# A change to a kernel

A Trainium2 kernel in Tile for eight cores. Each change is traced through the code before it is run; then its result is given, and at the end why.

## The inputs

From the reference program:

~~~python
kernel_name = 'mk_decoder_postln_d1_seqx_r4_422b66'
~~~

The reference program's inputs, by name, type and shape, before any split over the cores:

~~~text
x: bfloat16 [16, 128, 1024]
ctx_4096: bfloat16 [16, 128, 1024]
L0_attn_W_in: bfloat16 [4096, 1024]
L0_attn_conv_w: bfloat16 [2048, 4]
L0_attn_conv_b: bfloat16 [2048]
L0_attn_W_x: bfloat16 [96, 2048]
L0_attn_W_dt: bfloat16 [2048, 64]
L0_attn_b_dt: bfloat16 [2048]
L0_attn_A_log: bfloat16 [2048, 16]
L0_attn_D: bfloat16 [2048]
L0_attn_W_out: bfloat16 [1024, 2048]
L0_xattn_Wq: bfloat16 [512, 128]
L0_xattn_Wk: bfloat16 [512, 128]
L0_xattn_Wv: bfloat16 [512, 128]
L0_xattn_Wo: bfloat16 [128, 512]
L0_xattn_bo: bfloat16 [128]
L0_xattn_g: bfloat16 [1, 128, 1]
L0_ffn_router_w: bfloat16 [4, 1024]
L0_ffn_A: bfloat16 [4, 16, 1024]
L0_ffn_B: bfloat16 [4, 1024, 16]
~~~

## The kernel

This version passes the check below. Parts that the changes do not touch are left out, as marked.

~~~python
import contextlib
import math
import concourse.bass as bass
import concourse.tile as tile
from concourse import mybir
from concourse.masks import make_identity
from concourse.kernels.custom_comms.mesh import tile_mesh_allgather_device
BF = mybir.dt.bfloat16
F32 = mybir.dt.float32
ACT = mybir.ActivationFunctionType
ALU = mybir.AluOpType
AX = mybir.AxisListType
P = 128
H = 1024
DIN = 2048
KT = 16
N = 16
R = 64
NB = 2
HB = 8
def input_shard_spec():
    r = ("core_a", "core_b", "hbm")
    return {"x": (r, None, None), "ctx_4096": (r, None, None)}
def kernel(tc, ins, outs):
# ... lines 25 to 29 left out
    ):
        def st(shape, dt, name, tag=None, bufs=1):
            return cp.tile(shape, dt, name=name, tag=tag or name, bufs=bufs)
        def ps(tag, name, dt=F32, bufs=2):
            w = 512 if dt == F32 else 1024
            return pp.tile([P, w], dt, name=name, tag=tag, bufs=bufs)
        TAGS = {"pb": 2, "y": 1, "f": 1, "wo": 4}
# ... lines 37 to 40 left out
        def rps(which, name, dt=F32):
            lst, k = rot[which]
            rot[which][1] += 1
            t = lst[k % len(lst)]
            return ps(t, name, dt, TAGS[t])
        E = mybir.EngineType
# ... lines 47 to 50 left out
        WqT = st([P, 1, 512], BF, "WqT")
        WoT = st([P, 4, P], BF, "WoT")
        ctxTt = st([P, NB, HB, P], BF, "ctxTt")
        ctxT = [ctxTt[:, b] for b in range(NB)]
        wxT = st([P, KT, 96], BF, "wxT")
        ctx = st([P, NB, H], BF, "ctx")
        wv = st([P, 4, P], BF, "wv")
        smallw = st([16, 6 * P], BF, "smallw")
        alog = st([16, P, N], BF, "alog", "dB")
        wdt = st([P, KT, R], BF, "wdt")
        wdtT = st([R + 1, DIN], BF, "wdtT")
# ... lines 62 to 95 left out
        ident = st([P, P], BF, "ident")
# ... lines 97 to 109 left out
        hsel = st([P, 4, 8], BF, "hsel")
# ... lines 111 to 114 left out
        hselT = st([8, 512], BF, "hselT")
        nhselT = st([8, 512], BF, "nhselT")
# ... lines 117 to 120 left out
        NA = 2
# ... lines 122 to 127 left out
        kq = [(b, k, hf) for b in range(NB) for k in range(4) for hf in range(2)]
        def kmax():
            if kq:
                b, k, hf = kq.pop(0)
                pk = rps("pro", "kps")
                pe.matmul(pk[:], WkT[:, 0, k * P:(k + 1) * P], ctx[:, b, hf * 512:(hf + 1) * 512], start=True, stop=True)
                dve.tensor_reduce(mx2[:, b, k, hf:hf + 1], pk[:], AX.X, ALU.max)
        for _ in range(3):
            kmax()
        cvec = st([P, 6, KT], F32, "cvec")
        pt = rps("pro", "cvps", BF)
        for j in range(4):
            pe.transpose(pt[:, j * KT:(j + 1) * KT], smallw[:, 0:512].rearrange("k (p j) -> k j p", j=4)[:, j, :], ident[0:16, 0:16])
        for j in range(2):
            pe.transpose(pt[:, (4 + j) * KT:(5 + j) * KT], smallw[:, 512 + j * P:512 + (j + 1) * P], ident[0:16, 0:16])
        dve.tensor_copy(cvec[:].rearrange("p a b -> p (a b)"), pt[:, 0:6 * KT])
        for _ in range(3):
            kmax()
        nA = st([P, KT, N], F32, "nA")
        pt = rps("pro", "alps", BF)
        for n in range(N):
            pe.transpose(pt[:, n * KT:(n + 1) * KT], alog[:, :, n], ident[0:16, 0:16])
        act.activation(nA[:].rearrange("p k n -> p n k"), pt[:, 0:N * KT].rearrange("p (n k) -> p n k", n=N), ACT.Exp)
        act.preload_act_table_set("silu_and_others")
        for _ in range(2):
            kmax()
        u = st([P, KT, NB, P], BF, "u")
        cvd_t = st([P, 2, 2, 4, P], BF, "cvd_t", "gh")
        acc_t = st([P, 2, 2, NB, P], F32, "acc_t", "Cb")
        pssm = ps("y", "pssm", F32, 1)
        Dd = st([P, KT, P], BF, "Dd")
        convd = {}
        for s_ in range(1, 8, 2):
            if s_ == 5:
                pool.tensor_scalar(nA[:], nA[:], -1.0, None, ALU.mult)
            convd[s_] = cvd_t[:, (s_ // 2) % 2]
        def build_convd(s_):
            for j in range(2):
                for jj in range(4):
                    pool.tensor_scalar(convd[s_][:, j, jj, :], ident[:], cvec[:, jj, 2 * s_ + j:2 * s_ + j + 1], None, ALU.mult)
        build_convd(1)
        build_convd(3)
        def ssm_mm(kt):
            for b in range(NB):
                pe.matmul(pssm[:, b * 96:(b + 1) * 96], u[:, kt, b, :], wxT[:, kt, :], start=(kt == 0 and b == 0), stop=(kt == KT - 1), skip_group_check=True)
        def in_proj(s_):
            pi = rps("pro", "inps")
            for j in range(2):
                kt = 2 * s_ + j
                for hb in range(HB):
                    pe.matmul(pi[:, j * 256:(j + 1) * 256], win[kt // 4][:, hb, (kt % 4) * P:(kt % 4 + 1) * P], xT[:, hb, :], start=(hb == 0), stop=(hb == HB - 1))
            act.activation(xpads[s_ % 3][:, :, :, 3:], pi[:].rearrange("p (k b t) -> p k b t", k=2, b=NB), ACT.Copy)
        def conv(s_):
            xpad = xpads[s_ % 3]
            if s_ % 2:
                pc = rps("pro", "cvps2")
                for j in range(2):
                    for jj in range(4):
                        pe.matmul(pc[:, j * 256:(j + 1) * 256], convd[s_][:, j, jj, :], xpad[:, j, :, jj:jj + P], start=(jj == 0), stop=(jj == 3))
                srcs = [pc[:, j * 256:(j + 1) * 256].rearrange("p (b t) -> p b t", b=NB) for j in range(2)]
                if s_ + 4 < 8:
                    build_convd(s_ + 4)
            else:
                acc = acc_t[:, (s_ // 2) % 2]
                for j in range(2):
                    kt = 2 * s_ + j
                    dve.tensor_scalar(acc[:, j], xpad[:, j, :, 0:P], cvec[:, 0, kt:kt + 1], None, ALU.mult)
                    for jj in range(1, 4):
                        dve.scalar_tensor_tensor(acc[:, j], xpad[:, j, :, jj:jj + P], cvec[:, jj, kt:kt + 1], acc[:, j], ALU.mult, ALU.add)
                srcs = [acc[:, j] for j in range(2)]
            for j in range(2):
                kt = 2 * s_ + j
                act.activation(u[:, kt, :, :], srcs[j], ACT.Silu, bias=cvec[:, 4, kt:kt + 1])
        def wdt_tr(g4):
            pt = rps("pro", "wdtps", BF)
            for j in range(8):
                pe.transpose(pt[0:R, j * P:(j + 1) * P], wdt[:, g4 * 8 + j, :], ident[:])
            dve.tensor_copy(wdtT[0:R, g4 * 1024:(g4 + 1) * 1024], pt[0:R, :])
        for s_ in range(8):
            in_proj(s_)
            if s_ >= 1:
                conv(s_ - 1)
            kmax()
            if s_ >= 3:
                ssm_mm(2 * s_ - 6)
                ssm_mm(2 * s_ - 5)
        ssm_mm(10)
        ssm_mm(11)
        conv(7)
        act.preload_act_table_set("softplus")
        wdt_tr(0)
        ssm_mm(12)
        ssm_mm(13)
        wdt_tr(1)
        ssm_mm(14)
        ssm_mm(15)
        for kt in range(KT):
            pool.tensor_scalar(Dd[:, kt, :], ident[:], cvec[:, 5, kt:kt + 1], None, ALU.mult)
        ssm = st([P, NB, 96], F32, "ssm")
        dve.tensor_copy(ssm[:].rearrange("p b c -> p (b c)"), pssm[:, 0:192])
        sq = st([P, NB, 96], F32, "sq")
        dve.tensor_tensor(sq[:], ssm[:], ssm[:], ALU.mult)
        ssq = st([P, 3, NB], F32, "ssq")
        rms = st([P, 3, NB], F32, "rms")
        dve.tensor_reduce(ssq[:, 0, :], sq[:, :, 0:R], AX.X, ALU.add)
        dve.tensor_scalar(ssq[:, 0, :], ssq[:, 0, :], 1.0 / R, 1e-6, ALU.mult, ALU.add)
        pool.tensor_tensor(rms[:, 0, :], ssq[:, 0, :], c_mh[:, 0:2], ALU.pow)
        dve.tensor_reduce(ssq[:, 1:3, :].rearrange("p a b -> p b a"), sq[:, :, R:96].rearrange("p b (a n) -> p b a n", a=2), AX.X, ALU.add)
        dve.tensor_scalar(ssq[:, 1:3, :], ssq[:, 1:3, :], 1.0 / N, 1e-6, ALU.mult, ALU.add)
        pool.tensor_tensor(rms[:, 1:3, :].rearrange("p a b -> p (a b)"), ssq[:, 1:3, :].rearrange("p a b -> p (a b)"), c_mh[:, 0:4], ALU.pow)
        tsn = st([P, NB, R], BF, "tsn")
        Bf = st([P, NB, N], F32, "Bf")
        Cf = st([P, NB, N], BF, "Cf")
        for b in range(NB):
            dve.tensor_scalar(tsn[:, b, :], ssm[:, b, 0:R], rms[:, 0, b:b + 1], None, ALU.mult)
        pt = rps("pro", "tsps", BF)
        for b in range(NB):
            pe.transpose(pt[0:R, b * P:(b + 1) * P], tsn[:, b, :], ident[:])
        dve.tensor_copy(tsT[0:R, :, :].rearrange("p b t -> p (b t)"), pt[0:R, 0:256])
        for b in range(NB):
            dve.tensor_scalar(Cf[:, b, :], ssm[:, b, R + N:96], rms[:, 2, b:b + 1], None, ALU.mult)
        for b in range(NB):
            dve.tensor_scalar(Bf[:, b, :], ssm[:, b, R:R + N], rms[:, 1, b:b + 1], None, ALU.mult)
# ... lines 251 to 253 left out
        Cb = st([P, NB, N, P], BF, "Cb")
        dB = st([P, NB, N, P], BF, "dB")
        CT = st([32, P], BF, "CT")
        def dt_part(k2):
            pd = rps("pro", "dtps")
            for j in range(2):
                kt = 2 * k2 + j
                pe.matmul(pd[:, j * 256:(j + 1) * 256], wdtT[:, kt * P:(kt + 1) * P], tsT[:].rearrange("p b t -> p (b t)"), start=True, stop=True)
            act.activation(dt[:, 2 * k2:2 * k2 + 2, :, :].rearrange("p k b t -> p (k b t)"), pd[:], ACT.Softplus)
        def dtu_mul(k2, eng):
            eng.tensor_tensor(dtu[k2][:], dt[:, 2 * k2:2 * k2 + 2, :, :], u[:, 2 * k2:2 * k2 + 2, :, :], ALU.mult)
        def dtu_tr(k2, eng, which="fill"):
            pt = rps(which, "dtuTps", BF)
            for b in range(NB):
                for j in range(2):
                    pe.transpose(pt[:, (b * 2 + j) * P:(b * 2 + j + 1) * P], dtu[k2][:, j, b, :], ident[:])
            dtuT[k2] = st([P, NB, 256], BF, f"dtuT{k2}", "dtuT", 3)
            o, i = dtuT[k2][:], pt[:, 0:512].rearrange("p (b d) -> p b d", b=2)
            if eng is act:
                act.activation(o, i, ACT.Copy)
            else:
                eng.tensor_copy(o, i)
        def build_dB(b, q):
            for n in range(4 * q, 4 * q + 4):
                dve.tensor_scalar(dB[:, b, n, :], ident[:], Bf[:, b, n:n + 1], None, ALU.mult)
        def build_Cb(b, q, eng):
            pc = rps("fill", "cbps")
            for n in range(4):
                pe.matmul(pc[:, n * P:(n + 1) * P], onehot[:, b * N + 4 * q + n, :], CT[:], start=True, stop=True)
            o = Cb[:, b, 4 * q:4 * q + 4, :].rearrange("p n t -> p (n t)")
            if eng is act:
                act.activation(o, pc[:], ACT.Copy)
            else:
                eng.tensor_copy(o, pc[:])
        def do_a(kt, n):
            act.activation(a_buf[kt % NA][:, :, n, 1:P], dt[:, kt, :, 1:P], ACT.Exp, scale=nA[:, kt, n:n + 1])
        dt_part(0)
        pt = rps("pro", "CTps", BF)
        pe.transpose(pt[0:32, 0:P], Cf[:].rearrange("p b n -> p (b n)"), ident[:])
        build_dB(0, 0)
        dve.tensor_copy(CT[:], pt[0:32, 0:P])
        dtu_mul(0, dve)
        build_dB(0, 1)
        for k2 in range(1, 8):
            dt_part(k2)
            if k2 == 1:
                dtu_tr(0, dve)
            if k2 <= 3:
                dtu_mul(k2, pool)
        build_dB(1, 0)
        act.preload_act_table_set("exp_and_others")
        for n in range(4):
            do_a(0, n)
        build_Cb(0, 0, dve)
        build_Cb(0, 1, act)
        for n in range(4, 8):
            do_a(0, n)
        build_dB(1, 1)
        build_Cb(1, 0, dve)
        early = {
            0: [lambda: build_Cb(1, 1, act)],
            1: [lambda: build_dB(0, 2), lambda: build_Cb(0, 2, act)],
            2: [lambda: build_dB(0, 3), lambda: build_Cb(0, 3, act)],
            3: [lambda: build_dB(1, 2), lambda: build_Cb(1, 2, act), lambda: dtu_mul(4, dve)],
            4: [lambda: build_dB(1, 3), lambda: build_Cb(1, 3, act), lambda: dtu_mul(5, dve)],
            5: [lambda: dtu_mul(6, dve)],
            6: [lambda: dtu_mul(7, dve)],
        }
        gth = {}
        gh = st([P, KT, NB, P], BF, "gh")
        MT = [st([P, 4, P], BF, f"MT{b}") for b in range(NB)]
        W2 = st([P, 8, P], BF, "W2")
        rAT = st([P, HB, 68], BF, "rAT")
        BTt = st([P, H], BF, "BT", "wxT")
        BT = BTt[0:R, :]
# ... lines 329 to 338 left out
        for i in range(2):
            tr(out=woutT[i][:], in_=ins["L0_attn_W_out"][i * 512:(i + 1) * 512, :])
        def gate(k2):
            box = []
            def part(z):
                j, hh = z // 2, z % 2
                if z == 0:
                    box.append(rps("fill", "gtps"))
                pi = box[0]
                kt = 2 * k2 + j
                for hb in range(hh * 4, hh * 4 + 4):
                    pe.matmul(pi[:, j * 256:(j + 1) * 256], wing[kt // 4][:, hb, (kt % 4) * P:(kt % 4 + 1) * P], xT[:, hb, :], start=(hb == 0), stop=(hb == HB - 1))
                if z == 3:
                    act.activation(gh[:, 2 * k2:2 * k2 + 2, :, :].rearrange("p k b t -> p (k b t)"), pi[:], ACT.Copy, scale=0.5)
            return [lambda z=z: part(z) for z in range(4)]
        def gtanh(k2):
            gth[k2] = st([P, 512], BF, f"gth{k2}", "gth", 2)
            act.activation(gth[k2][:], gh[:, 2 * k2:2 * k2 + 2, :, :].rearrange("p k b t -> p (k b t)"), ACT.Tanh)
        def f_w2(o2_):
            pw = rps("fill", "w2ps")
            for k in range(4):
                pe.matmul(pw[:, k * P:(k + 1) * P], wv[o2_ * 64:o2_ * 64 + 64, k, :], WoT[o2_ * 64:o2_ * 64 + 64, k, :], start=True, stop=True)
            act.activation(W2[:].rearrange("p (k o) c -> p o k c", o=2)[:, o2_], pw[:].rearrange("p (k c) -> p k c", k=4), ACT.Copy)
        def f_misc():
            dve.tensor_scalar(gsc[:], gg[:], math.sqrt(128.0), None, ALU.mult)
            dve.tensor_tensor(bog[:], bo[:], gsc[:], ALU.mult)
            dve.tensor_copy(bof[:], bo[:])
            pt = rps("fill", "hselps", BF)
            for k in range(4):
                pe.transpose(pt[0:8, k * P:(k + 1) * P], hsel[:, k, :], ident[:])
            act.activation(hselT[:], pt[0:8, 0:512], ACT.Copy)
            act.activation(nhselT[:], pt[0:8, 0:512], ACT.Copy, scale=-1.0)
        def f_rA():
            pt = rps("fill", "rAps", BF)
            for hb in range(HB):
                pe.transpose(pt[:, hb * 68:(hb + 1) * 68], rA[0:68, hb * P:(hb + 1) * P], ident[0:68, 0:68])
            act.activation(rAT[:].rearrange("p a b -> p (a b)"), pt[:, 0:HB * 68], ACT.Copy)
        def f_BT():
            pt = rps("fill", "BTps", BF)
            for hb in range(HB):
                pe.transpose(pt[0:R, hb * P:(hb + 1) * P], Bn[:, hb, :, :].rearrange("p e r -> p (e r)"), ident[:])
            act.activation(BT, pt[0:R, :], ACT.Copy, scale=4.0)
        def ctx_items(b):
            mxb = st([P, 4], BF, f"mxb{b}")
            nmx = st([1, 512], BF, f"nmx{b}", "nmx", 1)
            kh = st([P, HB, 512], BF, f"kh{b}", "kh")
            G = st([P, 512], BF, f"G{b}", "G", 1)
            rks = st([P, 4], F32, f"rks{b}")
            def f0():
                dve.tensor_tensor(mxb[:], mx2[:, b, :, 0], mx2[:, b, :, 1], ALU.max)
                pt = rps("fill", "mxps", BF)
                for k in range(4):
                    pe.transpose(pt[0:1, k * P:(k + 1) * P], mxb[:, k:k + 1], ident[:])
                act.activation(nmx[:], pt[0:1, 0:512], ACT.Copy, scale=-1.0)
            def f1(t8):
                pk = rps("fill", "khps")
                pe.matmul(pk[:], ctx[:, b, t8 * P:(t8 + 1) * P], WkT[:, 0, :], start=True, stop=False)
                pe.matmul(pk[:], ones[0:1, :], nmx[:], start=False, stop=True)
                act.activation(kh[:, t8, :], pk[:], ACT.Exp)
            box = []
            def f2(hh):
                if hh == 0:
                    box.append(rps("fill", "gps"))
                for t8 in range(hh * 4, hh * 4 + 4):
                    pe.matmul(box[0][:], ctxT[b][:, t8, :], kh[:, t8, :], start=(t8 == 0), stop=(t8 == 7))
                if hh == 1:
                    act.activation(G[:], box[0][:], ACT.Copy)
            def f3():
                pks = rps("fill", "ksps")
                for k in range(4):
                    for t8 in range(8):
                        pe.matmul(pks[:, k:k + 1], kh[:, t8, k * P:(k + 1) * P], ones[:, 0:1], start=(t8 == 0), stop=(t8 == 7))
                dve.reciprocal(rks[:], pks[:, 0:4])
                dve.tensor_scalar(rks[:], rks[:], 64 ** -0.5, None, ALU.mult)
            def f4():
                pm = rps("fill", "mps")
                for h in range(8):
                    k, o = h // 2, (h % 2) * 64
                    pe.matmul(pm[o:o + 64, k * P:(k + 1) * P], G[:, h * 64:(h + 1) * 64], W2[:, h, :], start=True, stop=True)
                for k in range(4):
                    act.activation(MT[b][:, k, :], pm[:, k * P:(k + 1) * P], ACT.Copy, scale=rks[:, k:k + 1])
            return [f0] + [(lambda t8=t8: f1(t8)) for t8 in range(8)] + [lambda: f2(0), lambda: f2(1), f3, f4]
        ev = []
        for k2 in range(1, 8):
            ev.append((16 * k2 - 9 - (k2 > 4) * 4 * (k2 - 4), lambda k2=k2: dtu_tr(k2, act, "fill" if k2 < 5 else "f")))
        for k2 in range(8):
            for z, f in enumerate(gate(k2)):
                ev.append((3 + 7.5 * k2 + 1.8 * z, f))
            ev.append((16 * k2 + 10, lambda k2=k2: gtanh(k2)))
        misc = [lambda: f_w2(0), lambda: f_w2(1), f_misc] + ctx_items(0) + ctx_items(1) + [f_rA, f_BT]
        for i_, f in enumerate(misc):
            ev.append((7.5 + 1.8 * i_, f))
        ev.sort(key=lambda z: z[0])
        WO0 = 68
        yg = gh
        NU = KT * 8
        LAG = 5
        def unit(i):
            kt, w = i // 8, i % 8
            p, z = w // 2, w % 2
            hf, b = (p // 2, p % 2) if kt < KT - 1 else (p % 2, p // 2)
            return kt, hf, b, 2 * hf + z
        pbt, hct, wo = {}, {}, []
        ybank = ps("y", "ybank", F32, 1)
        xtok = st([P, NB, H], BF, "xtok", "ctx")
        def do_b(i):
            kt, hf, b, q = unit(i)
            pbt[i] = ps("pb", "pbps", F32, 2)
            pe.matmul(pbt[i][:], dtuT[kt // 2][:, b, (kt % 2) * P:(kt % 2 + 1) * P], dB[:, b, 4 * q:4 * q + 4, :], start=True, stop=True)
        hbox = []
        def do_scan(i):
            kt, hf, b, q = unit(i)
            if i % 2 == 0:
                hbox.append(st([P, 1024], BF, "h", "h", 3))
            h = hbox[-1]
            z = i % 2
# ... lines 455 to 464 left out
        def ycols(kt, b):
            return (kt % 2) * 256 + b * P
        def do_nsum(i):
            kt, hf, b, q = unit(i)
            if i % 8 == 0:
                c = ycols(kt, 0)
                pe.matmul(ybank[:, c:c + 256], Dd[:, kt, :], u[:, kt, :, :], start=True, stop=False, skip_group_check=True)
            hc = hct.pop(i)
            c = ycols(kt, b)
            for n in range(4):
                pe.matmul(ybank[:, c:c + P], ident[:], hc[:, n * P:(n + 1) * P], start=False, stop=(q == 3 and n == 3), skip_group_check=True)
        def do_gate(kt, b0, nb, eng):
            t2 = st([P, 256], BF, "t2", "t2", 2)
            c = ycols(kt, b0)
            g0 = (kt % 2) * 256 + b0 * P
            dve.scalar_tensor_tensor(t2[:, 0:nb * P], gth[kt // 2][:, g0:g0 + nb * P], 1.0, ybank[:, c:c + nb * P], ALU.add, ALU.mult)
            eng.tensor_tensor(yg[:, kt, b0:b0 + nb, :].rearrange("p b t -> p (b t)"), t2[:, 0:nb * P], gh[:, kt, b0:b0 + nb, :].rearrange("p b t -> p (b t)"), ALU.mult)
        def wo_start():
            for b in range(NB):
                for hf in range(2):
                    t = ps("wo", f"wops{b}{hf}", F32, 4)
                    pe.matmul(t[:], ident[:], xtok[:, b, hf * 512:(hf + 1) * 512], start=True, stop=False)
                    wo.append(t)
        def wo_mm(kt, z):
            b, hf = z // 2, z % 2
            pe.matmul(wo[z][:], yg[:, kt, b, :], woutT[hf][:, kt, :], start=False, stop=(kt == KT - 1))
        wk = 0
        do_b(0)
        for i in range(NU):
# ... lines 494 to 496 left out
            do_scan(i)
            for f in early.pop(i, []):
                f()
            if kt == 0 and w < 2:
                for n in range(8 + 4 * w, 12 + 4 * w):
                    do_a(0, n)
            if kt + 1 < KT:
                do_a(kt + 1, 2 * w)
                do_a(kt + 1, 2 * w + 1)
            if i - LAG >= 0:
                do_nsum(i - LAG)
            while ev and i >= ev[0][0]:
                ev.pop(0)[1]()
            if i == WO0 - 2:
                sp.dma_start(out=xtok[:], in_=x_in[:, :, :].rearrange("b t h -> t b h"))
            if w == LAG and kt >= 1:
                do_gate(kt - 1, 0, NB, pool)
            if i == WO0:
                wo_start()
            elif i > WO0:
                for _ in range(2 if i > NU - 8 else 1):
                    if wk // 4 <= (i - LAG - 2) // 8 - 1 and wk < 4 * (KT - 1):
                        wo_mm(wk // 4, wk % 4)
                        wk += 1
        while ev:
            ev.pop(0)[1]()
        act.preload_act_table_set("natural_log_exp_and_others")
        L_ = KT - 1
        for i in range(NU - LAG, NU - 4):
            do_nsum(i)
        do_gate(L_, 0, 1, dve)
        while wk < 4 * (KT - 1):
            wo_mm(wk // 4, wk % 4)
            wk += 1
        wo_mm(L_, 0)
        wo_mm(L_, 1)
        for i in range(NU - 4, NU):
            do_nsum(i)
        do_gate(L_, 1, 1, dve)
        wo_mm(L_, 2)
        wo_mm(L_, 3)
        HF = [slice(0, 512), slice(512, 1024)]
        x12 = st([P, 4, H], BF, "x12", "dB")
        x1 = [x12[:, b, :] for b in range(NB)]
        x2 = [x12[:, 2 + b, :] for b in range(NB)]
        et = st([P, 2, 4, 512], BF, "et", "Cb")
        et2 = st([P, 2, 4, 512], BF, "et2", "u")
        t8k = st([P, 4, H], BF, "t8k", "dt")
        o2t = st([P, 4, 2, 512], BF, "o2t", "kh")
        rst = st([P, 2, 512], BF, "rst", "W2")
        lst = st([P, 2, 512], F32, "lst", "ctxTt")
        rnt = st([P, 4, 512], F32, "rnt", "abuf0")
        mt2 = st([P, NB, H], BF, "mt2", "wdtT")
        def ln_stats(st6, src, hf):
            dve.bn_stats(st6[:, hf, :], src)
        def ln_scale(st6, b, tag):
            mv = st([P, 2], F32, f"mv{tag}{b}")
            dve.bn_aggr(mv[:], st6[:].rearrange("p a b -> p (a b)"))
            lv = st([P, 3], F32, f"lv{tag}{b}")
            act.activation(lv[:, 0:1], mv[:, 1:2], ACT.Ln, bias=c_eps[:, 0:1])
            act.activation(lv[:, 1:2], lv[:, 0:1], ACT.Exp, scale=-0.5)
            dve.tensor_scalar(lv[:, 2:3], mv[:, 0:1], lv[:, 1:2], -1.0, ALU.mult, ALU.mult)
            return mv, lv
        def ln_apply(lv, out_ap, src, eng, mv):
            if eng is act:
                act.activation(out_ap, src, ACT.Identity, bias=lv[:, 2:3], scale=lv[:, 1:2])
            else:
                dve.tensor_scalar(out_ap, src, mv[:, 0:1], lv[:, 1:2], ALU.subtract, ALU.mult)
        r2 = {}
        st6b = [st([P, 2, 6], F32, f"st6b{b}") for b in range(NB)]
        def ln1(b):
            st6 = st([P, 2, 6], F32, f"st6a{b}")
            for hf in range(2):
                ln_stats(st6, wo[b * 2 + hf][:], hf)
            mv, lv = ln_scale(st6, b, "a")
            yield
            for hf in range(2):
                ln_apply(lv, x1[b][:, HF[hf]], wo[b * 2 + hf][:], act if hf == 0 else dve, mv)
            yield
        def half(b, hf):
            sl = HF[hf]
            e = (et if b == 0 else et2)[:, hf]
            o2, sq2 = o2t[:, b * 2 + hf, 0, :], o2t[:, b * 2 + hf, 1, :]
            rn = rnt[:, b * 2 + hf, :]
            rs = rst[0:8, hf, :]
            ls = lst[0:8, hf, :]
            m = mt2[0:8, b, sl]
            nmax = st([P, 4, 8], BF, f"nmax{b}{hf}")
            for t4 in range(4):
                t8 = hf * 4 + t4
                pq = rps("any", "qps")
                pe.matmul(pq[:], x1[b][:, t8 * P:(t8 + 1) * P], WqT[:, 0, :], start=True, stop=True)
                dve.tensor_reduce(nmax[:, t4, :], pq[:].rearrange("p (h d) -> p h d", h=8), AX.X, ALU.max)
            yield
            pt = rps("any", "mxT", BF)
            for t4 in range(4):
                pe.transpose(pt[0:8, t4 * P:(t4 + 1) * P], nmax[:, t4, :], ident[:])
            act.activation(m, pt[0:8, 0:512], ACT.Copy)
            yield
            for k in range(4):
                pq = rps("any", "q2ps")
                pe.matmul(pq[:], WqT[:, 0, k * P:(k + 1) * P], x1[b][:, sl], start=True, stop=False)
                pe.matmul(pq[:], nhselT[:, k * P:(k + 1) * P], m, start=False, stop=True)
                act.activation(e[:, k, :], pq[:], ACT.Exp)
            yield
            psm = rps("any", "smps")
            for k in range(4):
                pe.matmul(psm[0:8, :], hsel[:, k, :], e[:, k, :], start=(k == 0), stop=(k == 3))
            act.activation(ls, psm[0:8, :], ACT.Ln)
            act.activation(rs, ls, ACT.Exp, scale=-1.0)
            yield
            for k in range(4):
                pr = rps("any", "rbps")
                pe.matmul(pr[:], hselT[:, k * P:(k + 1) * P], rs, start=True, stop=True)
                dve.tensor_tensor(e[:, k, :], pr[:], e[:, k, :], ALU.mult)
            yield
            po = rps("any", "o2ps")
            for k in range(4):
                pe.matmul(po[:], MT[b][:, k, :], e[:, k, :], start=(k == 0), stop=(k == 3))
            act.activation(sq2, po[:], ACT.Square, bias=bof[:])
            act.activation(o2, po[:], ACT.Identity, bias=bog[:], scale=gsc[:])
            yield
            pn = rps("any", "nps")
            pe.matmul(pn[:], ones[:], sq2, start=True, stop=True)
            act.activation(rn, pn[:], ACT.Ln)
            act.activation(rn, rn, ACT.Exp, scale=-0.5)
            dve.scalar_tensor_tensor(o2, rn, 1e12, o2, ALU.min, ALU.mult)
            yield
            pr = rps("any", "r2ps")
            pe.matmul(pr[:], ident[:], x1[b][:, sl], start=True, stop=False)
            pe.matmul(pr[:], ident[:], o2, start=False, stop=True)
            ln_stats(st6b[b], pr[:], hf)
            r2[b, hf] = pr
            yield
        def post(b):
            mv, lv = ln_scale(st6b[b], b, "b")
            yield
            for hf in range(2):
                ln_apply(lv, x2[b][:, HF[hf]], r2[b, hf][:], act if hf == 0 else dve, mv)
            pt = rps("any", "x2T", BF)
            for hb in range(HB):
                pe.transpose(pt[:, hb * P:(hb + 1) * P], x2[b][:, hb * P:(hb + 1) * P], ident[:])
            x2T = t8k[:, b, :].rearrange("p (a c) -> p a c", a=HB)
            act.activation(t8k[:, b, 0:512], pt[:, 0:512], ACT.Copy)
            dve.tensor_copy(t8k[:, b, 512:1024], pt[:, 512:1024])
            yield
            pl = rps("any", "lmps")
            for hb in range(HB):
                pe.matmul(pl[:, 0:68], x2T[:, hb, :], rAT[:, hb, :], start=(hb == 0), stop=(hb == HB - 1))
            lm = st([P, 68], F32, f"lm{b}")
            dve.tensor_copy(lm[:], pl[:, 0:68])
            lg = lm[:, 64:68]
            nm = st([P, 4], F32, f"nm{b}")
            dve.tensor_reduce(nm[:, 0:1], lg, AX.X, ALU.max, negate=True)
            ex = st([P, 4], F32, f"ex{b}")
            act.activation(ex[:], lg, ACT.Exp, bias=nm[:, 0:1])
            l_j = lg.unsqueeze(1).to_broadcast([P, 4, 4])
            l_e = lg.unsqueeze(2).to_broadcast([P, 4, 4])
            gt = st([P, 4, 4], F32, f"gt{b}")
            eq = st([P, 4, 4], F32, f"eq{b}")
            dve.tensor_tensor(eq[:], l_j, l_e, ALU.is_equal)
            dve.tensor_tensor(gt[:], l_j, l_e, ALU.is_gt)
            dve.tensor_tensor(eq[:], eq[:], trilt[:], ALU.mult)
            dve.tensor_tensor(gt[:], gt[:], eq[:], ALU.add)
            rk = st([P, 4], F32, f"rk{b}")
            dve.tensor_reduce(rk[:], gt[:], AX.X, ALU.add)
            gv = st([P, 4], F32, f"gv{b}")
            dve.scalar_tensor_tensor(gv[:], rk[:], 1.5, ex[:], ALU.is_lt, ALU.mult)
            yield
            dve.tensor_reduce(nm[:, 1:2], gv[:], AX.X, ALU.add)
            dve.reciprocal(nm[:, 2:3], nm[:, 1:2])
            gm = st([P, 4, 16], BF, f"gm{b}")
            dve.scalar_tensor_tensor(gm[:], lm[:, 0:64].rearrange("p (e r) -> p e r", e=4), nm[:, 2:3], gv[:].unsqueeze(2).to_broadcast([P, 4, 16]), ALU.mult, ALU.mult)
            yield
            pt = rps("any", "gmT", BF)
            pe.transpose(pt[0:R, 0:P], gm[:].rearrange("p e r -> p (e r)"), ident[:])
            gmT = st([R, P], BF, f"gmT{b}")
            dve.tensor_copy(gmT[:], pt[0:R, 0:P])
            yield
            st6 = st([P, 2, 6], F32, f"st6c{b}")
            r3 = []
            for hf in range(2):
                pd = rps("any", "dlps")
                pe.matmul(pd[:], ident[:], x2[b][:, HF[hf]], start=True, stop=False)
                pe.matmul(pd[:], gmT[:], BT[:, HF[hf]], start=False, stop=True)
                ln_stats(st6, pd[:], hf)
                r3.append(pd)
            yield
            mv, lv = ln_scale(st6, b, "c")
            mine = t8k[:, 2 + b, :]
            for hf in range(2):
                ln_apply(lv, mine[:, HF[hf]], r3[hf][:], act if hf == 0 else dve, mv)
            yield
        def run(gens):
            return [g for g in gens if next(g, 1) is None]
        l0, l1 = ln1(0), ln1(1)
        run([l0])
        run([l0, l1])
        h00, h01, h10, h11 = half(0, 0), half(0, 1), half(1, 0), half(1, 1)
        run([h00, l1])
        live = [h00, h01]
        step = 0
        p0 = p1 = None
        done0 = done1 = False
        while live or p0 is None or p1 is None:
            live = run(live)
            step += 1
            if step == 1:
                live.append(h10)
            if step == 2:
                live.append(h11)
            if p0 is None and (0, 0) in r2 and (0, 1) in r2:
                p0 = post(0)
                live.append(p0)
            if p1 is None and (1, 0) in r2 and (1, 1) in r2:
                p1 = post(1)
                live.append(p1)
        ms.close()
        for b in range(NB):
            mine = t8k[:, 2 + b, :]
# ... lines 717 to 723 left out
~~~

## The check

Each version is built for the chip and then run in the instruction-level simulator with its race detector on. The run must end, and the outputs must be finite and agree with the reference within bounds. A version can fail by a data race, a semaphore race, a deadlock, NaN or inf, wrong values, a read of memory that it has not written, or a refusal by the build. The simulator fills memory that was never written with NaN and refuses most reads of bytes that still belong to an earlier tile. Tile gives a tile its slot at its first write; tiles of one tag take their slots in the order in which the code first writes them, while other ready work may be reordered; a deadlock over slots is found when the kernel is built.

## Change 1, to the kernel above

~~~diff
--- before.py
+++ after.py
@@ -141,16 +141,15 @@
         for j in range(2):
             pe.transpose(pt[:, (4 + j) * KT:(5 + j) * KT], smallw[:, 512 + j * P:512 + (j + 1) * P], ident[0:16, 0:16])
         dve.tensor_copy(cvec[:].rearrange("p a b -> p (a b)"), pt[:, 0:6 * KT])
-        for _ in range(3):
+        for _ in range(4):
             kmax()
         nA = st([P, KT, N], F32, "nA")
-        pt = rps("pro", "alps", BF)
-        for n in range(N):
-            pe.transpose(pt[:, n * KT:(n + 1) * KT], alog[:, :, n], ident[0:16, 0:16])
-        act.activation(nA[:].rearrange("p k n -> p n k"), pt[:, 0:N * KT].rearrange("p (n k) -> p n k", n=N), ACT.Exp)
-        act.preload_act_table_set("silu_and_others")
-        for _ in range(2):
-            kmax()
+        def neg_a():
+            pt = rps("pro", "alps", BF)
+            for n in range(N):
+                pe.transpose(pt[:, n * KT:(n + 1) * KT], alog[:, :, n], ident[0:16, 0:16])
+            act.activation(nA[:].rearrange("p k n -> p n k"), pt[:, 0:N * KT].rearrange("p (n k) -> p n k", n=N), ACT.Exp)
+            act.preload_act_table_set("silu_and_others")
         u = st([P, KT, NB, P], BF, "u")
         cvd_t = st([P, 2, 2, 4, P], BF, "cvd_t", "gh")
         acc_t = st([P, 2, 2, NB, P], F32, "acc_t", "Cb")
@@ -205,9 +204,13 @@
             dve.tensor_copy(wdtT[0:R, g4 * 1024:(g4 + 1) * 1024], pt[0:R, :])
         for s_ in range(8):
             in_proj(s_)
+            if s_ == 0:
+                neg_a()
             if s_ >= 1:
                 conv(s_ - 1)
             kmax()
+            if s_ == 2:
+                kmax()
             if s_ >= 3:
                 ssm_mm(2 * s_ - 6)
                 ssm_mm(2 * s_ - 5)
@@ -236,7 +239,7 @@
         dve.tensor_scalar(ssq[:, 1:3, :], ssq[:, 1:3, :], 1.0 / N, 1e-6, ALU.mult, ALU.add)
         pool.tensor_tensor(rms[:, 1:3, :].rearrange("p a b -> p (a b)"), ssq[:, 1:3, :].rearrange("p a b -> p (a b)"), c_mh[:, 0:4], ALU.pow)
         tsn = st([P, NB, R], BF, "tsn")
-        Bf = st([P, NB, N], F32, "Bf")
+        Bf = st([P, NB, N], BF, "Bf")
         Cf = st([P, NB, N], BF, "Cf")
         for b in range(NB):
             dve.tensor_scalar(tsn[:, b, :], ssm[:, b, 0:R], rms[:, 0, b:b + 1], None, ALU.mult)
@@ -274,8 +277,8 @@
             else:
                 eng.tensor_copy(o, i)
         def build_dB(b, q):
-            for n in range(4 * q, 4 * q + 4):
-                dve.tensor_scalar(dB[:, b, n, :], ident[:], Bf[:, b, n:n + 1], None, ALU.mult)
+            qs = slice(4 * q, 4 * q + 4)
+            dve.tensor_tensor(dB[:, b, qs, :], ident[:].unsqueeze(1).to_broadcast([P, 4, P]), Bf[:, b, qs].unsqueeze(2).to_broadcast([P, 4, P]), ALU.mult)
         def build_Cb(b, q, eng):
             pc = rps("fill", "cbps")
             for n in range(4):
@@ -290,34 +293,32 @@
         dt_part(0)
         pt = rps("pro", "CTps", BF)
         pe.transpose(pt[0:32, 0:P], Cf[:].rearrange("p b n -> p (b n)"), ident[:])
-        build_dB(0, 0)
         dve.tensor_copy(CT[:], pt[0:32, 0:P])
         dtu_mul(0, dve)
-        build_dB(0, 1)
+        build_dB(0, 0)
         for k2 in range(1, 8):
             dt_part(k2)
-            if k2 == 1:
-                dtu_tr(0, dve)
-            if k2 <= 3:
+            if k2 == 3:
+                dtu_tr(0, dve, "pro")
+                build_dB(0, 1)
+                build_dB(1, 0)
+            if k2 < 7:
                 dtu_mul(k2, pool)
-        build_dB(1, 0)
         act.preload_act_table_set("exp_and_others")
         for n in range(4):
             do_a(0, n)
         build_Cb(0, 0, dve)
-        build_Cb(0, 1, act)
+        build_dB(1, 1)
         for n in range(4, 8):
             do_a(0, n)
-        build_dB(1, 1)
-        build_Cb(1, 0, dve)
+        build_Cb(0, 1, dve)
         early = {
-            0: [lambda: build_Cb(1, 1, act)],
+            0: [lambda: build_Cb(1, 0, act), lambda: build_Cb(1, 1, act)],
             1: [lambda: build_dB(0, 2), lambda: build_Cb(0, 2, act)],
-            2: [lambda: build_dB(0, 3), lambda: build_Cb(0, 3, act)],
-            3: [lambda: build_dB(1, 2), lambda: build_Cb(1, 2, act), lambda: dtu_mul(4, dve)],
-            4: [lambda: build_dB(1, 3), lambda: build_Cb(1, 3, act), lambda: dtu_mul(5, dve)],
-            5: [lambda: dtu_mul(6, dve)],
-            6: [lambda: dtu_mul(7, dve)],
+            2: [lambda: build_dB(0, 3), lambda: build_Cb(0, 3, dve)],
+            3: [lambda: build_dB(1, 2), lambda: build_Cb(1, 2, act)],
+            4: [lambda: build_dB(1, 3), lambda: build_Cb(1, 3, act)],
+            5: [lambda: dtu_mul(7, dve)],
         }
         gth = {}
         gh = st([P, KT, NB, P], BF, "gh")
@@ -369,67 +370,68 @@
             act.activation(hselT[:], pt[0:8, 0:512], ACT.Copy)
             act.activation(nhselT[:], pt[0:8, 0:512], ACT.Copy, scale=-1.0)
         def f_rA():
-            pt = rps("fill", "rAps", BF)
+            pt = rps("f", "rAps", BF)
             for hb in range(HB):
                 pe.transpose(pt[:, hb * 68:(hb + 1) * 68], rA[0:68, hb * P:(hb + 1) * P], ident[0:68, 0:68])
             act.activation(rAT[:].rearrange("p a b -> p (a b)"), pt[:, 0:HB * 68], ACT.Copy)
         def f_BT():
-            pt = rps("fill", "BTps", BF)
+            pt = rps("f", "BTps", BF)
             for hb in range(HB):
                 pe.transpose(pt[0:R, hb * P:(hb + 1) * P], Bn[:, hb, :, :].rearrange("p e r -> p (e r)"), ident[:])
             act.activation(BT, pt[0:R, :], ACT.Copy, scale=4.0)
-        def ctx_items(b):
+        def ctx_items(b, wh):
             mxb = st([P, 4], BF, f"mxb{b}")
             nmx = st([1, 512], BF, f"nmx{b}", "nmx", 1)
             kh = st([P, HB, 512], BF, f"kh{b}", "kh")
-            G = st([P, 512], BF, f"G{b}", "G", 1)
+            G = st([P, 512], BF, f"G{b}", "smallw", 1)
             rks = st([P, 4], F32, f"rks{b}")
             def f0():
                 dve.tensor_tensor(mxb[:], mx2[:, b, :, 0], mx2[:, b, :, 1], ALU.max)
-                pt = rps("fill", "mxps", BF)
+                pt = rps(wh, "mxps", BF)
                 for k in range(4):
                     pe.transpose(pt[0:1, k * P:(k + 1) * P], mxb[:, k:k + 1], ident[:])
                 act.activation(nmx[:], pt[0:1, 0:512], ACT.Copy, scale=-1.0)
             def f1(t8):
-                pk = rps("fill", "khps")
+                pk = rps(wh, "khps")
                 pe.matmul(pk[:], ctx[:, b, t8 * P:(t8 + 1) * P], WkT[:, 0, :], start=True, stop=False)
                 pe.matmul(pk[:], ones[0:1, :], nmx[:], start=False, stop=True)
                 act.activation(kh[:, t8, :], pk[:], ACT.Exp)
             box = []
             def f2(hh):
                 if hh == 0:
-                    box.append(rps("fill", "gps"))
+                    box.append(rps(wh, "gps"))
                 for t8 in range(hh * 4, hh * 4 + 4):
                     pe.matmul(box[0][:], ctxT[b][:, t8, :], kh[:, t8, :], start=(t8 == 0), stop=(t8 == 7))
                 if hh == 1:
                     act.activation(G[:], box[0][:], ACT.Copy)
             def f3():
-                pks = rps("fill", "ksps")
+                pks = rps(wh, "ksps")
                 for k in range(4):
                     for t8 in range(8):
                         pe.matmul(pks[:, k:k + 1], kh[:, t8, k * P:(k + 1) * P], ones[:, 0:1], start=(t8 == 0), stop=(t8 == 7))
                 dve.reciprocal(rks[:], pks[:, 0:4])
                 dve.tensor_scalar(rks[:], rks[:], 64 ** -0.5, None, ALU.mult)
             def f4():
-                pm = rps("fill", "mps")
+                pm = rps(wh, "mps")
                 for h in range(8):
                     k, o = h // 2, (h % 2) * 64
                     pe.matmul(pm[o:o + 64, k * P:(k + 1) * P], G[:, h * 64:(h + 1) * 64], W2[:, h, :], start=True, stop=True)
                 for k in range(4):
                     act.activation(MT[b][:, k, :], pm[:, k * P:(k + 1) * P], ACT.Copy, scale=rks[:, k:k + 1])
             return [f0] + [(lambda t8=t8: f1(t8)) for t8 in range(8)] + [lambda: f2(0), lambda: f2(1), f3, f4]
+        WO0 = 66
         ev = []
         for k2 in range(1, 8):
-            ev.append((16 * k2 - 9 - (k2 > 4) * 4 * (k2 - 4), lambda k2=k2: dtu_tr(k2, act, "fill" if k2 < 5 else "f")))
+            ev.append((16 * k2 - 9, lambda k2=k2: dtu_tr(k2, act, "fill" if k2 < 5 else "f")))
         for k2 in range(8):
             for z, f in enumerate(gate(k2)):
-                ev.append((3 + 7.5 * k2 + 1.8 * z, f))
-            ev.append((16 * k2 + 10, lambda k2=k2: gtanh(k2)))
-        misc = [lambda: f_w2(0), lambda: f_w2(1), f_misc] + ctx_items(0) + ctx_items(1) + [f_rA, f_BT]
-        for i_, f in enumerate(misc):
-            ev.append((7.5 + 1.8 * i_, f))
+                ev.append((5 + 7 * k2 + 1.75 * z, f))
+            ev.append((16 * k2 + 11.5, lambda k2=k2: gtanh(k2)))
+        for i_, f in enumerate([lambda: f_w2(0), lambda: f_w2(1), f_misc] + ctx_items(0, "fill")):
+            ev.append((11 + 3 * i_, f))
+        for i_, f in enumerate(ctx_items(1, "f") + [f_rA, f_BT]):
+            ev.append((WO0 + 4 + 3.4 * i_, f))
         ev.sort(key=lambda z: z[0])
-        WO0 = 68
         yg = gh
         NU = KT * 8
         LAG = 5
@@ -440,7 +442,7 @@
             return kt, hf, b, 2 * hf + z
         pbt, hct, wo = {}, {}, []
         ybank = ps("y", "ybank", F32, 1)
-        xtok = st([P, NB, H], BF, "xtok", "ctx")
+        xtok = st([P, NB, H], BF, "xtok", "wdtT")
         def do_b(i):
             kt, hf, b, q = unit(i)
             pbt[i] = ps("pb", "pbps", F32, 2)
@@ -503,7 +505,7 @@
             if kt + 1 < KT:
                 do_a(kt + 1, 2 * w)
                 do_a(kt + 1, 2 * w + 1)
-            if i - LAG >= 0:
+            if 0 <= i - LAG < NU - 6:
                 do_nsum(i - LAG)
             while ev and i >= ev[0][0]:
                 ev.pop(0)[1]()
@@ -518,12 +520,13 @@
                     if wk // 4 <= (i - LAG - 2) // 8 - 1 and wk < 4 * (KT - 1):
                         wo_mm(wk // 4, wk % 4)
                         wk += 1
+            if i == NU - 2:
+                do_nsum(NU - 6)
+                do_nsum(NU - 5)
         while ev:
             ev.pop(0)[1]()
         act.preload_act_table_set("natural_log_exp_and_others")
         L_ = KT - 1
-        for i in range(NU - LAG, NU - 4):
-            do_nsum(i)
         do_gate(L_, 0, 1, dve)
         while wk < 4 * (KT - 1):
             wo_mm(wk // 4, wk % 4)
@@ -532,21 +535,19 @@
         wo_mm(L_, 1)
         for i in range(NU - 4, NU):
             do_nsum(i)
-        do_gate(L_, 1, 1, dve)
-        wo_mm(L_, 2)
-        wo_mm(L_, 3)
+        def last_gate():
+            do_gate(L_, 1, 1, dve)
+            wo_mm(L_, 2)
+            wo_mm(L_, 3)
         HF = [slice(0, 512), slice(512, 1024)]
         x12 = st([P, 4, H], BF, "x12", "dB")
         x1 = [x12[:, b, :] for b in range(NB)]
         x2 = [x12[:, 2 + b, :] for b in range(NB)]
-        et = st([P, 2, 4, 512], BF, "et", "Cb")
-        et2 = st([P, 2, 4, 512], BF, "et2", "u")
+        eT = [st([P, 4, H], BF, "eT0", "Cb"), st([P, 4, H], BF, "eT1", "u")]
         t8k = st([P, 4, H], BF, "t8k", "dt")
         o2t = st([P, 4, 2, 512], BF, "o2t", "kh")
-        rst = st([P, 2, 512], BF, "rst", "W2")
-        lst = st([P, 2, 512], F32, "lst", "ctxTt")
         rnt = st([P, 4, 512], F32, "rnt", "abuf0")
-        mt2 = st([P, NB, H], BF, "mt2", "wdtT")
+        rrt = st([P, NB, H], F32, "rrt", "abuf1")
         def ln_stats(st6, src, hf):
             dve.bn_stats(st6[:, hf, :], src)
         def ln_scale(st6, b, tag):
@@ -562,7 +563,7 @@
                 act.activation(out_ap, src, ACT.Identity, bias=lv[:, 2:3], scale=lv[:, 1:2])
             else:
                 dve.tensor_scalar(out_ap, src, mv[:, 0:1], lv[:, 1:2], ALU.subtract, ALU.mult)
-        r2 = {}
+        r2 = set()
         st6b = [st([P, 2, 6], F32, f"st6b{b}") for b in range(NB)]
         def ln1(b):
             st6 = st([P, 2, 6], F32, f"st6a{b}")
@@ -573,46 +574,44 @@
             for hf in range(2):
                 ln_apply(lv, x1[b][:, HF[hf]], wo[b * 2 + hf][:], act if hf == 0 else dve, mv)
             yield
+        def item(b, t8):
+            pq = rps("any", "qps")
+            nmax = st([P, 8], BF, f"nmax{b}{t8}", "nmax", 4)
+            pe.matmul(pq[:], x1[b][:, t8 * P:(t8 + 1) * P], WqT[:, 0, :], start=True, stop=True, skip_group_check=True)
+            dve.tensor_reduce(nmax[:], pq[:].rearrange("p (h d) -> p h d", h=8), AX.X, ALU.max)
+            yield
+            pt = rps("any", "mxT", BF)
+            m = st([8, P], BF, f"m{b}{t8}", "m8", 4)
+            pe.transpose(pt[0:8, 0:P], nmax[:], ident[:])
+            act.activation(m[:], pt[0:8, 0:P], ACT.Copy)
+            yield
+            ee = st([P, 2, 512], BF, f"ee{b}{t8}", "h", 3)
+            pe.matmul(pq[:], m[:], nhselT[:], start=False, stop=True, skip_group_check=True)
+            act.activation(ee[:, 0, :], pq[:], ACT.Exp)
+            yield
+            rs = st([P, 2, 8], F32, f"rs{b}{t8}", "rs", 4)
+            e3 = ee[:, 0, :].rearrange("p (h d) -> p h d", h=8)
+            dve.tensor_reduce(rs[:, 0, :], e3, AX.X, ALU.add)
+            dve.reciprocal(rs[:, 1, :], rs[:, 0, :])
+            pool.tensor_tensor(ee[:, 1, :].rearrange("p (h d) -> p h d", h=8), e3, rs[:, 1, :].unsqueeze(2).to_broadcast([P, 8, 64]), ALU.mult)
+            yield
+            yield
+            pt = rps("any", "eTps", BF)
+            for k in range(4):
+                pe.transpose(pt[:, k * P:(k + 1) * P], ee[:, 1, k * P:(k + 1) * P], ident[:])
+            o, i_ = eT[b][:, :, t8 * P:(t8 + 1) * P], pt[:, 0:512].rearrange("p (k n) -> p k n", k=4)
+            if t8 % 2 == 0:
+                act.activation(o, i_, ACT.Copy)
+            else:
+                dve.tensor_copy(o, i_)
+            yield
         def half(b, hf):
             sl = HF[hf]
-            e = (et if b == 0 else et2)[:, hf]
             o2, sq2 = o2t[:, b * 2 + hf, 0, :], o2t[:, b * 2 + hf, 1, :]
             rn = rnt[:, b * 2 + hf, :]
-            rs = rst[0:8, hf, :]
-            ls = lst[0:8, hf, :]
-            m = mt2[0:8, b, sl]
-            nmax = st([P, 4, 8], BF, f"nmax{b}{hf}")
-            for t4 in range(4):
-                t8 = hf * 4 + t4
-                pq = rps("any", "qps")
-                pe.matmul(pq[:], x1[b][:, t8 * P:(t8 + 1) * P], WqT[:, 0, :], start=True, stop=True)
-                dve.tensor_reduce(nmax[:, t4, :], pq[:].rearrange("p (h d) -> p h d", h=8), AX.X, ALU.max)
-            yield
-            pt = rps("any", "mxT", BF)
-            for t4 in range(4):
-                pe.transpose(pt[0:8, t4 * P:(t4 + 1) * P], nmax[:, t4, :], ident[:])
-            act.activation(m, pt[0:8, 0:512], ACT.Copy)
-            yield
-            for k in range(4):
-                pq = rps("any", "q2ps")
-                pe.matmul(pq[:], WqT[:, 0, k * P:(k + 1) * P], x1[b][:, sl], start=True, stop=False)
-                pe.matmul(pq[:], nhselT[:, k * P:(k + 1) * P], m, start=False, stop=True)
-                act.activation(e[:, k, :], pq[:], ACT.Exp)
-            yield
-            psm = rps("any", "smps")
-            for k in range(4):
-                pe.matmul(psm[0:8, :], hsel[:, k, :], e[:, k, :], start=(k == 0), stop=(k == 3))
-            act.activation(ls, psm[0:8, :], ACT.Ln)
-            act.activation(rs, ls, ACT.Exp, scale=-1.0)
-            yield
-            for k in range(4):
-                pr = rps("any", "rbps")
-                pe.matmul(pr[:], hselT[:, k * P:(k + 1) * P], rs, start=True, stop=True)
-                dve.tensor_tensor(e[:, k, :], pr[:], e[:, k, :], ALU.mult)
-            yield
             po = rps("any", "o2ps")
             for k in range(4):
-                pe.matmul(po[:], MT[b][:, k, :], e[:, k, :], start=(k == 0), stop=(k == 3))
+                pe.matmul(po[:], MT[b][:, k, :], eT[b][:, k, sl], start=(k == 0), stop=(k == 3))
             act.activation(sq2, po[:], ACT.Square, bias=bof[:])
             act.activation(o2, po[:], ACT.Identity, bias=bog[:], scale=gsc[:])
             yield
@@ -620,19 +619,18 @@
             pe.matmul(pn[:], ones[:], sq2, start=True, stop=True)
             act.activation(rn, pn[:], ACT.Ln)
             act.activation(rn, rn, ACT.Exp, scale=-0.5)
+            yield
             dve.scalar_tensor_tensor(o2, rn, 1e12, o2, ALU.min, ALU.mult)
-            yield
-            pr = rps("any", "r2ps")
-            pe.matmul(pr[:], ident[:], x1[b][:, sl], start=True, stop=False)
-            pe.matmul(pr[:], ident[:], o2, start=False, stop=True)
-            ln_stats(st6b[b], pr[:], hf)
-            r2[b, hf] = pr
+            pool.tensor_tensor(rrt[:, b, sl], o2, x1[b][:, sl], ALU.add)
+            yield
+            ln_stats(st6b[b], rrt[:, b, sl], hf)
+            r2.add((b, hf))
             yield
         def post(b):
             mv, lv = ln_scale(st6b[b], b, "b")
             yield
             for hf in range(2):
-                ln_apply(lv, x2[b][:, HF[hf]], r2[b, hf][:], act if hf == 0 else dve, mv)
+                ln_apply(lv, x2[b][:, HF[hf]], rrt[:, b, HF[hf]], act if hf == 0 else dve, mv)
             pt = rps("any", "x2T", BF)
             for hb in range(HB):
                 pe.transpose(pt[:, hb * P:(hb + 1) * P], x2[b][:, hb * P:(hb + 1) * P], ident[:])
@@ -691,26 +689,34 @@
             return [g for g in gens if next(g, 1) is None]
         l0, l1 = ln1(0), ln1(1)
         run([l0])
-        run([l0, l1])
-        h00, h01, h10, h11 = half(0, 0), half(0, 1), half(1, 0), half(1, 1)
-        run([h00, l1])
-        live = [h00, h01]
-        step = 0
-        p0 = p1 = None
-        done0 = done1 = False
-        while live or p0 is None or p1 is None:
+        last_gate()
+        run([l0])
+        live = []
+        tick = 0
+        queue = [(b, t8) for b in range(NB) for t8 in range(8)]
+        nfin = {}
+        posted = set()
+        while queue or live or len(posted) < NB:
             live = run(live)
-            step += 1
-            if step == 1:
-                live.append(h10)
-            if step == 2:
-                live.append(h11)
-            if p0 is None and (0, 0) in r2 and (0, 1) in r2:
-                p0 = post(0)
-                live.append(p0)
-            if p1 is None and (1, 0) in r2 and (1, 1) in r2:
-                p1 = post(1)
-                live.append(p1)
+            if queue:
+                b, t8 = queue.pop(0)
+                g = item(b, t8)
+                next(g)
+                def fin(g=g, b=b, hf=t8 // 4):
+                    yield from g
+                    nfin[b, hf] = nfin.get((b, hf), 0) + 1
+                live.append(fin())
+            if tick < 2:
+                run([l1])
+            for b in range(NB):
+                for hf in range(2):
+                    if nfin.get((b, hf)) == 4:
+                        nfin[b, hf] = 0
+                        live.insert(0, half(b, hf))
+                if b not in posted and (b, 0) in r2 and (b, 1) in r2:
+                    posted.add(b)
+                    live.insert(0, post(b))
+            tick += 1
         ms.close()
         for b in range(NB):
             mine = t8k[:, 2 + b, :]
~~~

### Trace

1. Hunks in order.
   - Prologue: the second `kmax` burst goes from 3 to 4, and the `alps` transposes, the `Exp` into `nA` and the Silu table preload move into `def neg_a()`.
   - Main loop: `neg_a()` is called at `s_ == 0`, with one more `kmax()` at `s_ == 2`.
   - `Bf` becomes BF. `build_dB` becomes one broadcast `tensor_tensor`.
   - The order of `dt_part`, `dtu_mul`, `dtu_tr(0)`, `build_dB` and `build_Cb` changes, and so does `early`.
   - `f_rA`, `f_BT` and `ctx_items(1)` use rotation "f". `G` takes tag "smallw". `WO0` is 66 and event times are new.
   - `xtok` takes tag "wdtT". The tail `do_nsum` calls move.
   - `last_gate` is deferred. `eT`, `rrt`, `item`, a shorter `half` and a queue driver are new.

2. `kmax` count: `kq` holds 2*4*2 = 16 entries. Before: 3+3+2+8 = 16. After: 3+4+8+1 = 16. All of `mx2` is still written.

3. `neg_a` and its users. Who writes `nA` before its first read? The accesses in the new text are, in program order:
   - `nA = st([P, KT, N], F32, "nA")`, which only names the tile.
   - `def neg_a():`, whose body is not run here.
   - `u`, `cvd_t`, `acc_t`, `pssm` and `Dd` are made.
   - `for s_ in range(1, 8, 2):` with `if s_ == 5: pool.tensor_scalar(nA[:], nA[:], -1.0, None, ALU.mult)`.
   - `build_convd(1)`, `build_convd(3)`.
   - `for s_ in range(8):` with `in_proj(0)`, then `neg_a()`, which runs `act.activation(nA[:]..., ACT.Exp)`.

   Hand run of the set-up loop: `s_` takes 1, 3, 5, 7. It does not wait for the later loop that also uses `s_`. On its third trip the GpSimd multiply reads all 256 float32 of `nA` per partition. The name `nA` occurs in no earlier printed write, and `st` gives it its own tag.

4. Does some dependency put the `Exp` ahead of that multiply? Dependencies are tracked from accesses as the code issues them. The multiply comes first in that order, and the `Exp` becomes a later writer of the same bytes. The edge therefore runs from multiply to `Exp`, and no reordering may reverse it. In the old text the `Exp` stood directly after the `alps` transposes, ahead of the set-up loop, so the multiply saw written data. The multiply is now the tile's first access, and it reads bytes that nothing has written.

5. What follows in values? Even with the read set aside, the `Exp` later overwrites `nA` with positive exp(A_log), and the only negation has already run. `do_a` would use `scale=nA[:, kt, n:n + 1]`, giving exp(+dt*A) where a decay is meant. That is a second, later fault from the same move.

6. `build_dB`: the output slice `dB[:, b, qs, :]` is [P,4,128]. `ident` is broadcast over 4 and `Bf` over 128, and all operands are in SBUF from partition 0. `Bf` is written with scalar `rms[:, 1, b:b + 1]` before the first build. Shapes and engine agree.

7. `early` and the builds. `dB` and `Cb` quarters (0,0), (0,1), (1,0), (1,1), (0,2), (0,3), (1,2), (1,3) are all still issued: `build_dB` four before the loop and four at units 1 to 4; `build_Cb` (0,0), (0,1) before, (1,0) and (1,1) at unit 0. `unit(2)` has p=1, b=1 and q=0, so `Cb[1,0]` from unit 0 precedes it. `dtu_mul(7)` runs at unit 5, and `dtu_tr(7)` at 103. The storage of `dtu` lies in left-out lines.

8. Events against the `wo` tiles. The last "fill" uses are `gate(7)` at 5+49+5.25 = 59.25, `dtu_tr(4)` at 55, and the b=0 items at 11+3*15 = 56, all before unit 66. The "f" items end at 66+4+3.4*14 = 117.6. One overlap stands out: `f2(0)` of b=1 falls at 100.6 and `f2(1)` at 104, with `dtu_tr(7)` at 103 between them on "f". Can the single bank cycle? Completing `gps` needs `kh`, `ctxT[1]` and `G`, none of which needs `dtuT7`. The second half can thus run while the transposes wait, and no printed dependency closes a cycle.

9. Reused tags. `xtok` is 2*1024*2 = 4096 bytes, equal to `wdtT`'s 2048*2, and `wdtT` is last read in `dt_part(7)`. `G` is 1024 bytes inside `smallw`'s 1536. `eT` is 8192 bytes, equal to both `Cb` and `u`. `ctx` keeps its own slot for the late b=1 items. These fit.

10. Tail sums: in the loop `i - LAG` stops at 121 (i = 126). At the same i, `do_nsum(122)` and `do_nsum(123)` run, with `hct` made by `do_scan` up to 126. Units 124 to 127 follow outside. Every unit is summed once, and `do_gate(L_, 0, 1, dve)` follows units 120 to 123, which are b=0 for kt = 15.

11. `item`: `pq` is started with `start=True` over 512 columns and later receives `start=False` on the same columns. The Trainium skill's PSUM page says a matmul without the first flag accumulates where the written bit is set, and the first matmul sets it there. The DVE maximum between them is a synchronised read, which that page allows. `ee` has 3 slots: first write at tick T+2, last read at T+5, where the older item runs first in `live`, so three suffice. The "any" rotation is in left-out lines. Between `pq(T)` and the transposes of item T-3 at tick T+2, at most 6 tiles are allocated, counting a `half`. No printed line shows a cycle.

12. `half` and `post`: `rrt` is written by GpSimd from SBUF operands before `ln_stats` reads it, and `r2` gains both halves before `post` starts. `l1` runs at ticks 0 and 1, ahead of the b=1 items from tick 8. These close.

13. Weighing. The read of `nA` ahead of its only producer is certain on every schedule and comes in the prologue. The missing negation is a consequence met much later. The remaining places close or rest on unseen lines. The forecast is a stop at the multiply by -1.0, as a read of never-written memory.

Verdict before the run: it reads memory that it has not written, or goes out of bounds (chance of passing: 3 in 100).

### Result

The version deadlocked.

~~~text
concourse.bass_interp.DeadlockException: Deadlock detected!
Tile dtuTps_2326 (needed by I-2327, InstMatmult from kernel.py::272) is waiting for a slot of tag 'f' of pool 'psum' (bufs=1); all of that tag's slots are held by gps_2295.
If the tiles on a line above must be live at the same time, raise bufs= for their tag or give some of them another tag.
Core 0, ins I-2328, InstMatmult from kernel.py::272 deadlocked waiting for instruction I-2327, InstMatmult from kernel.py::272 to start in instruction I-2328
Core 0, ins I-2329, InstMatmult from kernel.py::272 deadlocked waiting for instruction I-2327, InstMatmult from kernel.py::272 to start in instruction I-2329
Core 0, ins I-2332, InstActivation from kernel.py::276 deadlocked waiting for instruction I-2327, InstMatmult from kernel.py::272 to complete in instruction I-2332
Core 0, ins I-2332, InstActivation from kernel.py::276 deadlocked waiting for instruction I-2329, InstMatmult from kernel.py::272 to complete in instruction I-2332
Core 0, ins I-2332, InstActivation from kernel.py::276 deadlocked waiting for instruction I-2330, InstMatmult 
~~~

## Trying a fix

Step 8 names this overlap but wrongly lets it pass. `dtuTps_2326` needs the single "f" slot, held by `gps_2295`. For b=1, `f2(0)` is due at 70 + 3.4*9 = 100.6 and `f2(1)` at 104; `dtu_tr(7)` is due at 16*7 - 9 = 103. The transposes thus stand in TensorE's order before the matmuls that finish `gps` and allow its slot to be released. The message ends inside its list of waits. The new event times and `ctx_items(1, "f")` set this off. A repair must keep `dtu_tr(7)` outside that pair; moving it to 100 does so and leaves the items alone. Steps 3 to 5 find a separate fault that this one hid: the negation of `nA` must follow its `Exp`.

~~~diff
--- before.py
+++ after.py
@@ -150,4 +150,5 @@
                 pe.transpose(pt[:, n * KT:(n + 1) * KT], alog[:, :, n], ident[0:16, 0:16])
             act.activation(nA[:].rearrange("p k n -> p n k"), pt[:, 0:N * KT].rearrange("p (n k) -> p n k", n=N), ACT.Exp)
+            pool.tensor_scalar(nA[:], nA[:], -1.0, None, ALU.mult)
             act.preload_act_table_set("silu_and_others")
         u = st([P, KT, NB, P], BF, "u")
@@ -158,6 +159,4 @@
         convd = {}
         for s_ in range(1, 8, 2):
-            if s_ == 5:
-                pool.tensor_scalar(nA[:], nA[:], -1.0, None, ALU.mult)
             convd[s_] = cvd_t[:, (s_ // 2) % 2]
         def build_convd(s_):
@@ -423,5 +422,5 @@
         ev = []
         for k2 in range(1, 8):
-            ev.append((16 * k2 - 9, lambda k2=k2: dtu_tr(k2, act, "fill" if k2 < 5 else "f")))
+            ev.append((16 * k2 - 9 - 3 * (k2 == 7), lambda k2=k2: dtu_tr(k2, act, "fill" if k2 < 5 else "f")))
         for k2 in range(8):
             for z, f in enumerate(gate(k2)):
~~~

At unit 100 the transposes come before `f2(0)` at 101, and no other "f" allocation falls between `f2(0)` and `f2(1)`. `dtuT[7]` then lives beside `dtuT[5]` at most and `dtuT[6]`, within three slots. `nA` is written, then negated once, before `do_a`. The risk is the tail: the "any" rotation is unseen, `pq` lives over two ticks, and another slot cycle or a left-out tag may have been hidden. A pass is more likely than not. Chance of passing: 70 in 100.

The patched version passed the check.

The run confirms the two repairs, in three hunks, together: no slot cycle, no read of unwritten `nA`, values within bounds. It tests neither repair alone, and the patched version was not run on a chip. The patch cures the fault. The "must" before the patch is too strong, since the message also offers another tag for one of the tiles. In the patch `dtuT[7]` is filled three units earlier, and the Pool multiply, now placed in `neg_a`, stands ahead of `build_convd(5)` and `build_convd(7)`. The move of `neg_a` into the main loop is kept.

## Why change 1 failed

The check's message gives the rule: tiles live together under one tag need enough `bufs`, and "f" has one. The message names `gps_2295` as the holder and shows later TensorE instructions waiting for I-2327 to start. The printed part ends before any line for `f2(1)`, but the patch that builds alters the use of "f" only by moving `dtu_tr(7)` out of the pair; its other hunks touch only `nA`. Before change 1 both halves of `f2` used "fill". For `nA` the rule is that dependencies follow code order, so the first write must be issued before a read. The `Exp` then stood ahead of the set-up loop.

On a chip. The build stops while the instructions are being ordered, so no program exists and nothing reaches a chip.

The trace in hindsight. Step 8 had the exact place, 100.6, 103 and 104 on one bank, and then closed it with "The second half can thus run while the transposes wait". It checked the data needs of `f2(1)` (`kh`, `ctxT[1]`, `G`) and assumed that later TensorE work would pass a transpose that has no slot. The check says that other ready work may be reordered, which does not promise this. `TAGS` has `"f": 1`, and the three event times show a tile held open across another tile's first write on that tag. That was enough to suspect the deadlock before the run.

Steps 3 to 5 describe a genuine order fault in the failing version. Its effect was not seen in a run, because the build stopped first, and step 13 wrongly ranked it ahead of a deadlock found at build. The patched version does not have that fault.

To carry over. When work split over several scheduled events uses a PSUM tag with one buffer, sort the event times and check that no other tile of that tag is first written between the first and last use of the split tile. Data independence of the second half does not show that it can pass the stalled instruction.
